# A change to a kernel

A Trainium2 kernel in raw Bass. Each change is traced through the code before it is run; then its result is given, and at the end why.

## The inputs

From the reference program:

~~~python
kernel_name = 'mk_xattn_ffn_d2_seqx_r8_58e187'
~~~

The reference program's inputs, by name, type and shape:

~~~text
x: float32 [32, 64, 256]
ctx_1024: float32 [32, 64, 128]
L0_xattn_Wq: float32 [256, 256]
L0_xattn_bq: float32 [256]
L0_xattn_Wk: float32 [128, 256]
L0_xattn_bk: float32 [256]
L0_xattn_Wv: float32 [128, 256]
L0_xattn_bv: float32 [256]
L0_xattn_Wkv_dca: float32 [128, 512]
L0_xattn_bkv_dca: float32 [512]
L0_xattn_qn_w: float32 [16]
L0_xattn_qn_b: float32 [16]
L0_xattn_kn_w: float32 [16]
L0_xattn_kn_b: float32 [16]
L0_xattn_kn_dca_w: float32 [16]
L0_xattn_kn_dca_b: float32 [16]
L0_xattn_Wo: float32 [256, 256]
L0_xattn_bo: float32 [256]
L0_ffn_gate_w: float32 [256, 768]
L0_ffn_up_w: float32 [256, 768]
L0_ffn_down_w: float32 [768, 256]
L0_ffn_gate_scale: float32 [768]
L0_ffn_up_scale: float32 [768]
L0_ffn_down_scale: float32 [256]
L1_xattn_Wq: float32 [256, 2048]
L1_xattn_Wk: float32 [128, 2048]
L1_xattn_Wv: float32 [128, 2048]
L1_xattn_Wo: float32 [2048, 256]
L1_xattn_gq: float32 [128]
L1_xattn_gk: float32 [128]
L1_ffn_w_gating: float32 [2, 256, 1024]
L1_ffn_w_linear: float32 [1024, 256]
~~~

## The kernel

This version passes the check below. Parts that the changes do not touch are left out, as marked.

~~~python
from contextlib import ExitStack
import numpy as np
import concourse.bass as bass
from concourse import mybir
F32 = mybir.dt.float32
F32R = mybir.dt.float32r
BF16 = mybir.dt.bfloat16
F8 = mybir.dt.float8e4
U32 = mybir.dt.uint32
U16 = mybir.dt.uint16
ALU = mybir.AluOpType
ACT = mybir.ActivationFunctionType
AX = mybir.AxisListType
P = 128
B, S, D, CD = 32, 64, 256, 128
ROWS = B * S
NT = ROWS // P
KD = D // P
PER = P // S
H = 16
LN_EPS = 1e-5
HD0 = D // H
DCA = 16
MAIN = S - DCA
QK_EPS = 1e-6
SCALE0 = HD0 ** -0.5
PAD = 32
GRP = P // PAD
NCH = H // GRP
I0 = 768
J0 = I0 // P
GT = 4
GR = GT * P
NG = NT // GT
DH = 128
RMS_EPS = 1e-5
SCALE1 = DH ** 0.5
HC = 4
TS = H // HC
NP = NT // 2
NS = 2 * TS
PH = 2 * HC
# ... lines 43 to 47 left out
W_CHUNK = 256
W0_CHUNKS = W0_COLS // W_CHUNK
W_PIECE = 1024
W_PIECES = W1_COLS // W_PIECE
NU = NP * NS
W2_CHUNKS = W2_COLS // W_CHUNK
W2_FIRST = 6
ROOTS = [(0, 0, 4), (0, 4, 4), (0, 8, 4), (0, 12, 4)] + [(phase, GT * g, GT) for phase in (1, 2, 3) for g in range(NG)]
def rooted(phase, t):
    return 1 + next(n for n, (p, t0, k) in enumerate(ROOTS) if p == phase and t0 <= t < t0 + k)
E4M3_LEAST = 2.0 ** -6
E4M3_IN_BF16 = 1.5 * 2.0 ** 4
RSQRT_MAGIC = float(0x5F3759DF)
def after(eng, sem, count):
    if isinstance(count, int) and count <= 0:
        return
    eng.wait_ge(sem, count)
def run_steps(first, last, step):
    for i in range(first, last):
        step(i, i % 2)
def run_units(step):
    for i in range(NU + 5):
        step(i, *divmod(i, NS))
def run_groups(steps, step):
    for g in range(NG):
        for j in range(steps):
            step(g, j, j % 2)
def live(i, n):
    return not isinstance(i, int) or 0 <= i < n
def build(nc, A, out):
# ... lines 78 to 81 left out
    root = ExitStack()
    with root:
        def sb(stack, name, shape, dt=F32):
            return stack.enter_context(nc.sbuf_tensor(name, shape, dt))
        def sem(name):
            return root.enter_context(nc.semaphore(name))
        banks = root.enter_context(nc.psum_tensor("banks", [P, 8 * 512], F32))
        bank = [banks[:, 512 * k:512 * (k + 1)] for k in range(8)]
# ... lines 90 to 112 left out
        w1_hi = sb(root, "w1_hi", [P, W1_COLS], F32R)
        w1_lo = sb(root, "w1_lo", [P, W1_COLS], F32R)
        w1_q = [w[:, 0:KD * H * DH].rearrange("p (k n) -> p k n", k=KD) for w in (w1_hi, w1_lo)]
        w1_k = [w[:, KD * H * DH:W1_COLS] for w in (w1_hi, w1_lo)]
        s0 = ExitStack()
        w0 = sb(s0, "w0", [P, W0_COLS], F32R)
        w0_gu = w0[:, 0:KD * 2 * I0].rearrange("p (k s n) -> p k s n", k=KD, s=2)
        w0_down = w0[:, KD * 2 * I0:W0_COLS].rearrange("p (j n) -> p j n", j=J0)
        s0.close()
        m_lo = sb(root, "m_lo", [P, H, D], F32R)
        w2_raw = sb(root, "w2_raw", [P, 2, W_CHUNK])
        sa = ExitStack()
        wq_hi = sb(sa, "wq_hi", [P, KD, D], F32R)
        wq_lo = sb(sa, "wq_lo", [P, KD, D], F32R)
        wkv_hi = sb(sa, "wkv_hi", [P, 2, 2, D], F32R)
        wkv_lo = sb(sa, "wkv_lo", [P, 2, 2, D], F32R)
        bo_bc = sb(sa, "bo_bc", [P, D])
        bqk = sb(sa, "bqk", [P, 2, D])
        bv = sb(sa, "bv", [P, D])
# ... lines 132 to 163 left out
        hid_hi = sb(sf, "hid_hi", [P, 2, GR], F32R)
        hid_lo = sb(sf, "hid_lo", [P, 2, GR], F32R)
        y_tmp = sb(sf, "y_tmp", [P, GT, D])
        above_sa = sb(sf, "above_sa", [P, 4672])
        w1_raw = sb(sf, "w1_raw", [P, W1_COLS])
        f_xhat = sb(sf, "f_xhat", [P, GT, D])
        c_xhat = sb(sf, "c_xhat", [P, GT, D])
        sf.close()
        sm = ExitStack()
        m_hi = sb(sm, "m_hi", [P, H, D], F32R)
        sv = ExitStack()
        wv_raw = w1_raw[:, 0:H * DH].rearrange("p (h n) -> p h n", h=H)
        wo_raw = w1_raw[:, H * DH:H * (DH + D)].rearrange("p (h n) -> p h n", h=H)
        above_y = sb(sv, "above_y", [P, GT, D])
        wvT = sb(sv, "wvT", [P, 4, CD])
        sv.close()
        sc = ExitStack()
        c_ctx = sb(sc, "c_ctx", [P, 2, 2, CD])
        k_ctx = sb(sc, "k_ctx", [P, 2, 2, PER, CD])
# ... lines 183 to 191 left out
        sums = sb(sc, "sums", [P, 2, 2 * HC])
        var1 = sb(sc, "var1", [P, 2 * HC])
        rstd1 = sb(sc, "rstd1", [P, 2, 2 * HC])
        pr = sb(sc, "pr", [P, 2, HC, S])
        pmax = sb(sc, "pmax", [P, HC])
        psums = sb(sc, "psums", [P, HC])
        pinv = sb(sc, "pinv", [P, 2, HC])
        p_n = sb(sc, "p_n", [P, 2, HC, S])
        pT = sb(sc, "pT", [P, HC, P])
        z_hi = sb(sc, "z_hi", [P, 2, HC, P], F32R)
        z_lo = sb(sc, "z_lo", [P, 2, HC, P], F32R)
        sc.close()
        sm.close()
        sd = ExitStack()
        xT8 = sb(sd, "xT8", [P, KD, ROWS], F8)
        d_xhat = sb(sd, "d_xhat", [P, 2, D])
        gate_b = sb(sd, "gate_b", [P, 2, GR], BF16)
        gelu_b = sb(sd, "gelu_b", [P, 2, GR], BF16)
        up_b = sb(sd, "up_b", [P, 2, GR], BF16)
        hid_b = sb(sd, "hid_b", [P, 2, GR], BF16)
# ... lines 212 to 244 left out
        w1_hi_ready, w1_lo_ready = sem("w1_hi_ready"), sem("w1_lo_ready")
        f_xhat_ready, fT_done, fT_hi, fT_lo = sem("f_xhat_ready"), sem("fT_done"), sem("fT_hi"), sem("fT_lo")
        gate_done, up_done, down_done = sem("gate_done"), sem("up_done"), sem("down_done")
        silu_ready, hid_ready, hid_hi_ready, hid_lo_ready = sem("silu_ready"), sem("hid_ready"), sem("hid_hi_ready"), sem("hid_lo_ready")
        f_scaled, f_updated = sem("f_scaled"), sem("f_updated")
        piece_in = [sem(f"piece_in{n}") for n in range(W_PIECES)]
        w2_in = [sem("w2_in0"), sem("w2_in1")]
        w2_magic, w2_added, w2_ready = sem("w2_magic"), sem("w2_added"), sem("w2_ready")
        wvo_in, g_in = sem("wvo_in"), sem("g_in")
        wvT_done, wvT_ready, m_done, m_hi_ready, m_lo_ready = sem("wvT_done"), sem("wvT_ready"), sem("m_done"), sem("m_hi_ready"), sem("m_lo_ready")
        c_ctx_in = [sem("c_ctx_in0"), sem("c_ctx_in1")]
        k_ctx_in = [sem("k_ctx_in0"), sem("k_ctx_in1")]
        g_ready, sums_set = sem("g_ready"), sem("sums_set")
        c_xhat_ready, cxT_done, cxT_hi, cxT_lo = sem("c_xhat_ready"), sem("cxT_done"), sem("cxT_hi"), sem("cxT_lo")
        cT_done, cT_hi, cT_lo = sem("cT_done"), sem("cT_hi"), sem("cT_lo")
        k_done, k_sq_ready, k_sum_ready, k_scaled = sem("k_done"), sem("k_sq_ready"), sem("k_sum_ready"), sem("k_scaled")
        q_done, qT_ready, q_sq_ready, q_sum_ready = sem("q_done"), sem("qT_ready"), sem("q_sq_ready"), sem("q_sum_ready")
        var_ready, root1 = sem("var_ready"), sem("root1")
        s_done = sem("s_done")
        kT_done, kT_ready = sem("kT_done"), sem("kT_ready")
        q_copied, qT_done = sem("q_copied"), sem("qT_done")
        pmax_ready, p_shifted, p_scaled, p_exp, psum_ready, pinv_ready, p_ready = [
            sem(n) for n in ("pmax_ready", "p_shifted", "p_scaled", "p_exp", "psum_ready", "pinv_ready", "p_ready")]
        pT_done, pT_ready = sem("pT_done"), sem("pT_ready")
        z_done, z_hi_ready, z_lo_ready, out_done, c_updated = [
            sem(n) for n in ("z_done", "z_hi_ready", "z_lo_ready", "out_done", "c_updated")]
        d_xhat_ready, dT_done, dT_ready = sem("d_xhat_ready"), sem("dT_done"), sem("dT_ready")
        d_gate_done, d_up_done, d_down_done = sem("d_gate_done"), sem("d_up_done"), sem("d_down_done")
        gate_b_ready, gelu_ready, up_b_ready, hid_b_ready, hid8_ready = [
            sem(n) for n in ("gate_b_ready", "gelu_ready", "up_b_ready", "hid_b_ready", "hid8_ready")]
        h_steps = sem("h_steps")
        d_rounded_y, d_updated = sem("d_rounded_y"), sem("d_updated")
        k_bank = (bank[1], bank[7])
        block = root.enter_context(nc.Block())
        A_FIRST, A_LAST = -1, NT + 2
        GUESS_N, NEWT_N, AFF_N = 4, 12, 4
        LN_N = 1 + GUESS_N
        BIAS_DMAS = 4 + PER * (4 + 2 + 4)
        def clip(n):
            return min(n, NT) if isinstance(n, int) else n
        def newton_steps(eng, done, base, y, half, tmp, first=0, last=NEWT_N):
            for n in range(first, last, 4):
                if n:
                    eng.wait_ge(done, base + n)
                eng.tensor_tensor(tmp, y, y, ALU.mult).then_inc(done, 1)
                eng.wait_ge(done, base + n + 1)
                eng.tensor_tensor(tmp, tmp, half, ALU.mult).then_inc(done, 1)
                eng.wait_ge(done, base + n + 2)
                eng.tensor_tensor(tmp, three_half[:, :].to_broadcast(tmp.shape), tmp, ALU.subtract).then_inc(done, 1)
                eng.wait_ge(done, base + n + 3)
                eng.tensor_tensor(y, y, tmp, ALU.mult).then_inc(done, 1)
        def first_guess(eng, done, base, half, var_sum, scale, eps, y):
            eng.tensor_scalar(half, var_sum, scale * 0.5, eps * 0.5, ALU.mult, ALU.add).then_inc(done, 1)
            eng.tensor_scalar(y, var_sum, scale, eps, ALU.mult, ALU.add).then_inc(done, 1)
            eng.wait_ge(done, base + 2)
            eng.tensor_scalar(y.bitcast(U32), y.bitcast(U32), 1, None, ALU.logical_shift_right).then_inc(done, 1)
            eng.wait_ge(done, base + 3)
            eng.tensor_scalar(y.bitcast(U32), y.bitcast(U32), -1.0, RSQRT_MAGIC, ALU.mult, ALU.add).then_inc(done, 1)
        def weights_in(eng, g, j):
            u, chunks = J0 * g + j, W_PIECE // W_CHUNK
            if u % chunks == 0:
                eng.wait_ge(piece_in[u // chunks], 16)
        def e4m3_magic(eng, done, base, w, magic):
            eng.tensor_scalar(magic.bitcast(U32), w.bitcast(U32), 0x7F800000, None, ALU.bitwise_and).then_inc(done, 1)
            eng.wait_ge(done, base + 1)
            eng.tensor_scalar(magic, magic, E4M3_LEAST, 1.5 * 2.0 ** 20, ALU.max, ALU.mult).then_inc(done, 1)
        def moments(dve, phase, t0, n):
            for t in range(t0, t0 + n):
                dve.wait_ge(row_steps, NT * phase + t + 1)
                dve.bn_aggr(row_stats[:, t, :], row_bn[:, t, :]).then_inc(row_aggr, 1)
        def roots(pool, phase, t0):
            n = rooted(phase, t0)
            tiles = bass.ds(t0, GT)
            pool.wait_ge(row_aggr, NT * phase + t0 + GT)
            pool.tensor_tensor(row_v[:, :], row_stats[:, tiles, 1], row_eps[:, :].to_broadcast([P, GT]), ALU.add).then_inc(row_added, 1)
            pool.wait_ge(row_added, n)
            pool.tensor_tensor(row_rstd[:, tiles, 0], row_v[:, :], minus_half[:, :].to_broadcast([P, GT]), ALU.pow).then_inc(row_ready, 1)
        def bias(eng, dst, src):
            eng.dma_start(dst, src).then_inc(bias_in, 16)
        def bias_rows(eng, b):
            main, dca = slice(b * S, b * S + MAIN), slice(b * S + MAIN, (b + 1) * S)
            for half, name in enumerate(("L0_xattn_bk", "L0_xattn_bv")):
                both = A[name].rearrange("(h two d) -> two h d", two=2, d=HD0)
                heads = slice(half * H // 2, (half + 1) * H // 2)
                bias(eng, bqk[main, 1, :].rearrange("p (h d) -> p h d", d=HD0)[:, heads, :], both[0].partition_broadcast(MAIN))
                bias(eng, bv[main, :].rearrange("p (h d) -> p h d", d=HD0)[:, heads, :], both[1].partition_broadcast(MAIN))
            bias(eng, bqk[dca, 1, :], A["L0_xattn_bkv_dca"][0:D].partition_broadcast(DCA))
            bias(eng, bv[dca, :], A["L0_xattn_bkv_dca"][D:2 * D].partition_broadcast(DCA))
            for dst, name in ((ln_w, "w"), (ln_b, "b")):
                bias(eng, dst[main, 1, :], A["L0_xattn_kn_" + name].partition_broadcast(MAIN))
                bias(eng, dst[dca, 1, :], A["L0_xattn_kn_dca_" + name].partition_broadcast(DCA))
        @block.sync
        def _(sp):
# ... lines 338 to 353 left out
            sp.dma_start(gate_sc[:, :], A["L0_ffn_gate_scale"].rearrange("(j p) -> p j", p=P),
                         allow_slow_non_contiguous=True).then_inc(sc_in, 16)
            sp.dma_start(up_sc[:, :], A["L0_ffn_up_scale"].rearrange("(j p) -> p j", p=P),
                         allow_slow_non_contiguous=True).then_inc(sc_in, 16)
            sp.dma_start(down_sc[:, :], A["L0_ffn_down_scale"].partition_broadcast(P)).then_inc(sc_in, 16)
            def step(i, k):
                t = i + 1
                if live(t, NT) and live(t - 2, NT):
                    sp.wait_ge(xT_done, t - 1)
                    sp.dma_start(a_ctx[:, (k + 1) % 2, :], ctx_dram[t]).then_inc(ctx_in[(k + 1) % 2], 16)
# ... lines 364 to 368 left out
                sp.dma_start(w1_raw[:, cols], wide[piece // 2][:, half]).then_inc(piece_in[piece], 16)
            sp.wait_ge(w1_lo_ready, H * DH // W_CHUNK)
            sp.dma_start(wv_raw, A["L1_xattn_Wv"].rearrange("p (h n) -> p h n", h=H)).then_inc(wvo_in, 16)
            for half in range(2):
                hs = slice(half * H // 2, (half + 1) * H // 2)
                sp.wait_ge(w1_lo_ready, (H * DH + (half + 1) * H // 2 * D) // W_CHUNK)
                sp.dma_start(wo_raw[:, hs, :], A["L1_xattn_Wo"].rearrange("(h p) n -> p h n", p=P)[:, hs, :]).then_inc(wvo_in, 16)
            for n, name in enumerate(("gq", "gk")):
                sp.dma_start(gq_gk[:, n:n + 1], A["L1_xattn_" + name].rearrange("(p n) -> p n", n=1)).then_inc(g_in, 16)
            sp.wait_ge(m_lo_ready, H // 2)
            def load_c(p):
                after(sp, cT_done, p - 1)
                rows = ctx_rows[p * 2 * P:(p + 1) * 2 * P, :].rearrange("(a r) d -> r a d", a=2)
                sp.dma_start(c_ctx[:, p % 2, :, :], rows).then_inc(c_ctx_in[p % 2], 16)
            def load_k(p):
                after(sp, z_done, TS * (p - 1))
                keys = ctx_rows[p * 2 * P:(p + 1) * 2 * P, :].rearrange("(a b r) d -> r a b d", a=2, b=PER)
                for half in range(2):
                    sp.dma_start(k_ctx[half * S:(half + 1) * S, p % 2, :, :, :], keys).then_inc(k_ctx_in[p % 2], 16)
            gu = [A["L1_ffn_w_gating"][s][k * P:(k + 1) * P, :] for k in range(KD) for s in range(2)]
            down = A["L1_ffn_w_linear"].rearrange("(j p) n -> j p n", p=P)
            def load_w2(c):
                per = I1 // W_CHUNK
                part = gu[c // per][:, c % per * W_CHUNK:(c % per + 1) * W_CHUNK] if c < 2 * KD * per else down[c - 2 * KD * per]
                after(sp, w2_ready, c - 1)
                sp.dma_start(w2_raw[:, c % 2, :], part).then_inc(w2_in[c % 2], 16)
# ... lines 395 to 477 left out
            def step(g, j, par):
                u = J0 * g + j
                cols = bass.ds(u * W_CHUNK, W_CHUNK)
                weights_in(pool, g, j)
                pool.wait_ge(w1_hi_ready, u + 1)
                pool.tensor_tensor(w1_lo[:, cols], w1_raw[:, cols], w1_hi[:, cols].bitcast(F32), ALU.subtract).then_inc(w1_lo_ready, 1)
                pool.wait_ge(hid_hi_ready, u + 1)
                after(pool, down_done, u - 1)
                pool.tensor_tensor(hid_lo[:, par, :], hid[:, par, :], hid_hi[:, par, :].bitcast(F32), ALU.subtract).then_inc(hid_lo_ready, 1)
                if j == 3 and g > 0:
                    roots(pool, 2, GT * (g - 1))
# ... lines 489 to 524 left out
        def _(dve):
# ... lines 526 to 530 left out
            def centre(base, views, sums):
                n = len(views)
                for view, total in zip(views, sums):
                    dve.tensor_reduce(total, view, AX.X, ALU.add).then_inc(centred, 1)
                dve.wait_ge(centred, base + n)
                dve.tensor_scalar(qk_mean[:, :], qk_mean[:, :], 1.0 / HD0, None, ALU.mult).then_inc(centred, 1)
                if n > 1:
                    dve.tensor_scalar(qk_half[:, :], qk_half[:, :], 1.0 / HD0, None, ALU.mult).then_inc(centred, 1)
                dve.wait_ge(centred, base + n + (2 if n > 1 else 1))
                for view, total in zip(views, sums):
                    dve.tensor_tensor(view, view, total.unsqueeze(2).to_broadcast(view.shape), ALU.subtract).then_inc(centred, 1)
# ... lines 542 to 555 left out
            def normalised(t, k):
                after(dve, xT_done, t - 1)
                dve.wait_ge(row_ready, rooted(0, t))
                dve.tensor_scalar(a_xhat[:, k, :], x_sb[:, t, :], row_stats[:, t, 0:1], row_rstd[:, t, :],
                                  ALU.subtract, ALU.mult).then_inc(xhat_ready, 1)
            normalised(0, 0)
            def normal(t, to, done, turned):
                phase = 1 if to is f_xhat else 2
                dve.wait_ge(row_ready, rooted(phase, t))
                after(dve, turned, (t - GT) // 2 + 1)
                dve.tensor_scalar(to[:, t % GT, :], x_sb[:, t, :], row_stats[:, t, 0:1], row_rstd[:, t, :],
                                  ALU.subtract, ALU.mult).then_inc(done, 1)
            def lo_of(n, source, hi, done):
                dve.wait_ge(hi, n + 1)
                cols = slice(2 * n * P, 2 * (n + 1) * P)
                dve.tensor_tensor(xT_lo[:, :, cols].rearrange("p k (a n) -> p a k n", a=2), source[:, :].rearrange("p (a k n) -> p a k n", a=2, k=KD),
                                  xT_hi[:, :, cols].bitcast(F32).rearrange("p k (a n) -> p a k n", a=2), ALU.subtract).then_inc(done, 1)
# ... lines 573 to 703 left out
            def group_scaled(g):
                dve.wait_ge(down_done, J0 * (g + 1))
                after(dve, f_updated, 2 * g)
                for b in range(2):
                    two = bank[4 + b][:, :].rearrange("p (r n) -> p r n", r=2)
                    dve.tensor_tensor(y_tmp[:, 2 * b:2 * b + 2, :], two, down_sc[:, :].unsqueeze(1).to_broadcast([P, 2, D]), ALU.mult).then_inc(f_scaled, 1)
            def group_output(g):
                for b in range(2):
                    rows = x_sb[:, GT * g + 2 * b:GT * g + 2 * b + 2, :]
                    dve.wait_ge(f_scaled, 2 * g + b + 1)
                    dve.tensor_tensor(rows, y_tmp[:, 2 * b:2 * b + 2, :], rows, ALU.add).then_inc(f_updated, 1)
                for b in range(2):
                    dve.wait_ge(f_updated, 2 * g + b + 1)
                    for r in range(2):
                        t = GT * g + 2 * b + r
                        dve.bn_stats(row_bn[:, t, :], x_sb[:, t, :]).then_inc(row_steps, 1)
            run_groups(J0, step)
            lo_of(2 * (NG - 2) + 1, bank[7], cxT_hi, cxT_lo)
            group_scaled(NG - 1)
            group_output(NG - 1)
            moments(dve, 2, NT - GT, GT)
            for n in range(H // 2):
                dve.wait_ge(m_hi_ready, n + 1)
                dve.tensor_tensor(m_lo[:, 2 * n:2 * n + 2, :].rearrange("p h n -> p (h n)"), bank[1 + n % 2][:, :],
                                  m_hi[:, 2 * n:2 * n + 2, :].bitcast(F32).rearrange("p h n -> p (h n)"), ALU.subtract).then_inc(m_lo_ready, 1)
            dve.wait_ge(m_lo_ready, H // 2)
            dve.memset(sums[:, :, :], 1.0).then_inc(sums_set, 1)
            dve.wait_ge(sums_set, 1)
            dve.wait_ge(g_in, 2 * 16)
            dve.tensor_tensor(gk_q[:, :], gq_gk[:, 0:1], gq_gk[:, 1:2], ALU.mult).then_inc(g_ready, 1)
            for t in range(NT - GT, NT):
                normal(t, c_xhat, c_xhat_ready, cxT_done)
            for n in range(NT // 2 - 2, NT // 2):
                lo_of(n, bank[6 + n % 2], cxT_hi, cxT_lo)
            def ctx_lo(p, pp):
                dve.wait_ge(cT_hi, p + 1)
                dve.tensor_tensor(c_cT_lo[:, pp, :, :], bank[1][:, 2 * P:4 * P].rearrange("p (a n) -> p a n", a=2),
                                  c_cT_hi[:, pp, :, :].bitcast(F32), ALU.subtract).then_inc(cT_lo, 1)
            ctx_lo(0, 0)
            def step(i, p, s):
                par = i % 2
                if s == 5 and 0 < p <= NP:
                    output(p - 1)
                w = i - 5
                if live(w, NU):
                    dve.wait_ge(z_hi_ready, w + 1)
                    dve.tensor_tensor(z_lo[:, w % 2, :, :].rearrange("p c n -> p (c n)"), bank[4 + w % 2][:, :],
                                      z_hi[:, w % 2, :, :].bitcast(F32).rearrange("p c n -> p (c n)"), ALU.subtract).then_inc(z_lo_ready, 1)
                u = i - 3
                if live(u, NU):
                    dve.wait_ge(p_exp, u + 1)
                    dve.tensor_reduce(psums[:, :], pr[:, 1 - par, :, :], AX.X, ALU.add).then_inc(psum_ready, 1)
                    dve.wait_ge(psum_ready, u + 1)
                    after(dve, p_ready, u - 1)
                    dve.reciprocal(pinv[:, 1 - par, :], psums[:, :]).then_inc(pinv_ready, 1)
                if live(i, NU):
                    dve.wait_ge(k_sq_ready, i + 1)
# ... lines 761 to 773 left out
                if live(u, NU):
# ... lines 775 to 777 left out
                    after(dve, p_ready, u - 1)
                    dve.tensor_tensor(pr[:, par, :, :], s4, pmax[:, :].unsqueeze(2).to_broadcast([P, HC, S]), ALU.subtract).then_inc(p_shifted, 1)
                if live(i, NU):
                    dve.wait_ge(root1, i + 1)
# ... lines 782 to 784 left out
            def output(p):
                dve.wait_ge(out_done, NS * (p + 1))
                tiles = bass.ds(2 * p, 2)
                dve.tensor_tensor(x_sb[:, tiles, :], bank[6][:, :].rearrange("p (a n) -> p a n", a=2), x_sb[:, tiles, :], ALU.add).then_inc(c_updated, 1)
                dve.wait_ge(c_updated, p + 1)
                for a in range(2):
                    dve.bn_stats(row_bn[:, 2 * p + a, :], x_sb[:, 2 * p + a, :]).then_inc(row_steps, 1)
                moments(dve, 3, 2 * p, 2)
            run_units(step)
            output(NP - 1)
            def transposed8(t, k):
                after(dve, dT_done, t - 1)
                dve.wait_ge(row_ready, rooted(3, t))
                dve.tensor_scalar(d_xhat[:, k, :], x_sb[:, t, :], row_stats[:, t, 0:1], row_rstd[:, t, :],
                                  ALU.subtract, ALU.mult).then_inc(d_xhat_ready, 1)
            for t in range(GT):
                transposed8(t, t % 2)
            def step(g, j, par):
                u = J1 * g + j
                if j < GT and live(g + 1, NG):
                    transposed8(GT * (g + 1) + j, j % 2)
                if live(u - 1, NG * J1):
                    hidden8(u - 1, 1 - par)
                if j == 2 and live(g - 1, NG):
                    group_output8(g - 1)
            def hidden8(u, par):
# ... lines 811 to 820 left out
                after(dve, d_down_done, u - 1)
                dve.tensor_tensor(hid8[:, par, :], h_sum[:, :], h_magic_b[:, :], ALU.subtract).then_inc(hid8_ready, 1)
            def group_output8(g):
                for b in range(2):
                    if b == 0:
                        dve.wait_ge(d_down_done, J1 * (g + 1))
                    after(dve, d_updated, GT * g + 2 * b)
                    two = bank[4 + b][:, :].rearrange("p (r n) -> p r n", r=2)
                    rows = x_sb[:, bass.ds(GT * g + 2 * b, 2), :]
                    dve.tensor_copy(y_b[:, :, :], two).then_inc(d_rounded_y, 1)
                    dve.wait_ge(d_rounded_y, 2 * g + b + 1)
                    dve.tensor_tensor(rows, y_b[:, :, :], rows, ALU.add).then_inc(d_updated, 2)
# ... lines 833 to 836 left out
        def _(act):
# ... lines 838 to 848 left out
            def hi_of(n, source, turned, done):
                act.wait_ge(turned, n + 1)
                cols = slice(2 * n * P, 2 * (n + 1) * P)
                act.activation(xT_hi[:, :, cols].rearrange("p k (a n) -> p a k n", a=2), source[:, :].rearrange("p (a k n) -> p a k n", a=2, k=KD), ACT.Copy).then_inc(done, 1)
            def step(i, k):
                par, nxt = k % 2, (k + 1) % 2
                t = i + 1
                if live(t, NT):
                    act.wait_ge(xT_done, t + 1)
                    after(act, v_done, t - 1)
                    act.activation(a_xT_hi[:, nxt, :, :], bank[0][:, 0:D].rearrange("p (k n) -> p k n", k=KD), ACT.Copy).then_inc(xT_hi_ready, 1)
                    keys = bank[0][:, D:D + P].rearrange("p (b s) -> p b s", b=PER)
                    for seg, (lo, hi) in enumerate(((0, MAIN), (MAIN, S))):
                        act.activation(a_cT_hi[:, nxt, seg, :, :, lo:hi],
                                       keys[:, :, lo:hi].unsqueeze(2).to_broadcast([P, PER, 2, hi - lo]), ACT.Copy).then_inc(xT_hi_ready, 1)
                t = i - 1
                if live(t, NT):
# ... lines 866 to 869 left out
                if live(t, NT):
                    act.wait_ge(o_done, t + 1)
                    after(act, oT_done, t)
                    act.activation(o_rows[:, :], bank[7][:, 0:D], ACT.Copy).then_inc(o_rows_ready, 1)
                    act.wait_ge(oT_done, t + 1)
                    after(act, y_done, t)
                    act.activation(oT[:, :, :].rearrange("p k n -> p (k n)"), bank[7][:, D:2 * D], ACT.Copy).then_inc(o_evac, 1)
                t = i
                if live(t, NT):
                    act.wait_ge(t_done, t + 1)
                    after(act, s_group, GRP * t)
                    for s in range(2):
                        act.activation(qkT[:, s, :, :].rearrange("p c n -> p (c n)"), bank[3 + s][:, :], ACT.Copy).then_inc(t_evac, 1)
                t = i + 1
                if live(t, NT):
# ... lines 885 to 888 left out
                if live(t, NT):
                    act.wait_ge(pt_done, t + 1)
                    after(act, o_done, t)
                    for s in range(2):
                        act.activation(probT[:, 4 * s:4 * s + 4, :].rearrange("p c n -> p (c n)"), bank[3 + s][:, :], ACT.Copy).then_inc(pt_evac, 1)
                if i == NT:
                    for n in range(2):
                        hi_of(n, bank[n], fT_done, fT_hi)
            run_steps(A_FIRST, A_LAST, step)
            def hidden_hi(u, par):
                act.wait_ge(hid_ready, u + 1)
                after(act, down_done, u - 1)
                act.activation(hid_hi[:, par, :], hid[:, par, :], ACT.Copy).then_inc(hid_hi_ready, 1)
            def step(g, j, par):
                u = J0 * g + j
# ... lines 904 to 913 left out
                cols = bass.ds(u * W_CHUNK, W_CHUNK)
                act.activation(w1_hi[:, cols], w1_raw[:, cols], ACT.Copy).then_inc(w1_hi_ready, 1)
            run_groups(J0, step)
            hidden_hi(NG * J0 - 1, 1)
            for n in range(H // 2):
                if n % 2 == 0:
                    act.wait_ge(wvT_done, n // 2 + 1)
                    after(act, m_done, n)
                    act.activation(wvT[:, :, :].rearrange("p h n -> p (h n)"), bank[0][:, :], ACT.Copy).then_inc(wvT_ready, 1)
                act.wait_ge(m_done, n + 1)
                act.activation(m_hi[:, 2 * n:2 * n + 2, :].rearrange("p h n -> p (h n)"), bank[1 + n % 2][:, :], ACT.Copy).then_inc(m_hi_ready, 1)
            for n in range(NT // 2 - 2, NT // 2):
                hi_of(n, bank[6 + n % 2], cxT_done, cxT_hi)
            def ctx_hi(p, pp):
                act.wait_ge(cT_done, p + 1)
                act.activation(c_cT_hi[:, pp, :, :].rearrange("p a n -> p (a n)"), bank[1][:, 2 * P:4 * P], ACT.Copy).then_inc(cT_hi, 1)
            ctx_hi(0, 0)
            act.wait_ge(g_ready, 1)
            def step(i, p, s):
                par = i % 2
                w = i - 5
                if live(w, NU):
                    act.wait_ge(z_done, w // 2 + 1)
                    after(act, out_done, w - 1)
                    act.activation(z_hi[:, w % 2, :, :].rearrange("p c n -> p (c n)"), bank[4 + w % 2][:, :], ACT.Copy).then_inc(z_hi_ready, 1)
                u = i - 3
                if live(u, NU):
                    act.wait_ge(p_scaled, u + 1)
                    act.activation(pr[:, 1 - par, :, :], pr[:, 1 - par, :, :], ACT.Exp, scale=SCALE1).then_inc(p_exp, 1)
                if live(i, NU):
                    act.wait_ge(k_done, i + 1)
                    after(act, k_sum_ready, i)
                    act.activation(k_sq[:, :, :].rearrange("p h n -> p (h n)"), k_bank[par][:, :], ACT.Square).then_inc(k_sq_ready, 1)
                    act.wait_ge(q_done, i + 1)
                    after(act, qT_done, i)
                    act.activation(q_rows[:, :, :].rearrange("p h n -> p (h n)"), bank[0][:, :], ACT.Copy).then_inc(q_copied, 1)
                    after(act, q_sum_ready, i)
                    act.activation(q_sq[:, :, :].rearrange("p h n -> p (h n)"), bank[0][:, :], ACT.Square).then_inc(q_sq_ready, 1)
                u = i - 1
                if live(u, NU):
                    act.wait_ge(kT_done, u + 1)
                    after(act, s_done, u - 1)
                    act.activation(kT[:, 1 - par, :, :].rearrange("p h n -> p (h n)"), bank[2][:, :], ACT.Copy, scale=gk_q[:, :]).then_inc(kT_ready, 1)
                u = i - 3
                if live(u, NU):
                    act.wait_ge(pT_done, u + 1)
                    after(act, z_done, u // 2)
                    act.activation(pT[:, 2 * (u % 2):2 * (u % 2) + 2, :].rearrange("p c n -> p (c n)"), k_bank[1 - par][:, 0:HC // 2 * P], ACT.Copy).then_inc(pT_ready, 1)
                if s == 5 and live(i + 3, NU):
                    ctx_hi(p + 1, (p + 1) % 2)
                if live(i, NU):
                    act.wait_ge(qT_done, i + 1)
                    after(act, s_done, i - 1)
                    act.activation(qT[:, par, :, :].rearrange("p h n -> p (h n)"), bank[2][:, :], ACT.Copy).then_inc(qT_ready, 1)
            run_units(step)
            def transposed_evac(t, k):
                act.wait_ge(dT_done, t + 1)
                act.activation(xT8[:, :, bass.ds(t * P, P)], bank[6 + k][:, 0:D].rearrange("p (k n) -> p k n", k=KD), ACT.Copy, saturate=False).then_inc(dT_ready, 1)
            for t in range(GT):
                transposed_evac(t, t % 2)
            def step(g, j, par):
                u = J1 * g + j
                act.wait_ge(d_gate_done, u + 1)
                after(act, gelu_ready, u - 1)
                act.activation(gate_b[:, par, :], bank[par][:, :], ACT.Copy).then_inc(gate_b_ready, 1)
                act.wait_ge(d_up_done, u + 1)
                after(act, hid_b_ready, u - 1)
                act.activation(up_b[:, par, :], bank[2 + par][:, :], ACT.Copy).then_inc(up_b_ready, 1)
                if live(u - 1, NG * J1):
                    gelu(u - 1, 1 - par)
                if 1 <= j <= GT and live(g + 1, NG):
                    transposed_evac(GT * (g + 1) + j - 1, (j - 1) % 2)
            def gelu(u, par):
                act.wait_ge(gate_b_ready, u + 1)
                after(act, hid_b_ready, u - 1)
                act.activation(gelu_b[:, par, :], gate_b[:, par, :], ACT.Gelu_apprx_tanh).then_inc(gelu_ready, 1)
            run_groups(J1, step)
            gelu(NG * J1 - 1, 1)
        def three(out_, w, v, start, stop, last_of=None):
            (wh, wl), (vh, vl) = w, v
            nc.tensor.matmul(out_, wh, vh, start=start, stop=False)
            nc.tensor.matmul(out_, wh, vl, start=False, stop=False)
            return nc.tensor.matmul(out_, wl, vh, start=False, stop=stop)
        def each_once(cT):
            return cT.rearrange("p b c s -> p (b c s)")[:, S:3 * S]
        @block.tensor
        def _(pe):
# ... lines 1001 to 1003 left out
            def turned(n, to, source, ready, done, free):
                pe.wait_ge(ready, 2 * n + 2)
                if free is not None:
                    pe.wait_ge(*free)
                for a in range(2):
                    for kk in range(KD):
                        last = nc.tensor.transpose(to[:, (a * KD + kk) * P:(a * KD + kk + 1) * P], source[:, (2 * n + a) % GT, kk * P:(kk + 1) * P], ident[:, :])
                last.then_inc(done, 1)
# ... lines 1012 to 1103 left out
            def down(g, j, par):
                u = J0 * g + j
                pe.wait_ge(hid_lo_ready, u + 1)
                if j == 0:
                    after(pe, f_scaled, 2 * g)
                for r in range(GT):
                    for n, part in enumerate((hid_hi, hid_lo)):
                        last = nc.tensor.matmul(bank[4 + r // 2][:, (r % 2) * D:(r % 2 + 1) * D],
                                                part[:, par, r * P:(r + 1) * P], w0_down[:, j, :],
                                                start=j == 0 and n == 0 and r % 2 == 0,
                                                stop=j == J0 - 1 and n == 1, skip_group_check=True)
                last.then_inc(down_done, 1)
# ... lines 1116 to 1139 left out
            down(NG - 1, J0 - 1, 1)
            pe.wait_ge(wvo_in, 3 * 16)
            for n in range(H // 2):
                if n % 2 == 0:
                    after(pe, wvT_ready, n // 2)
                    for hh in range(4):
                        last = nc.tensor.transpose(bank[0][:, hh * P:(hh + 1) * P], wv_raw[:, 2 * n + hh, :], ident[:, :])
                    last.then_inc(wvT_done, 1)
                    pe.wait_ge(wvT_ready, n // 2 + 1)
                after(pe, m_lo_ready, n - 1)
                for e in range(2):
                    h = 2 * n + e
                    last = nc.tensor.matmul(bank[1 + n % 2][:, e * D:(e + 1) * D], wvT[:, h % 4, :], wo_raw[:, h, :], start=True, stop=True)
                last.then_inc(m_done, 1)
            pe.wait_ge(m_lo_ready, H // 2)
            for n in range(NT // 2 - 2, NT // 2):
                turned(n, bank[6 + n % 2], c_xhat, c_xhat_ready, cxT_done, (cxT_lo, n - 1))
            pe.wait_ge(cxT_lo, NT // 2)
            def ctx_T(p, pp):
                pe.wait_ge(c_ctx_in[pp], 8 * (p - pp) + 16)
                for a in range(2):
                    last = nc.tensor.transpose(bank[1][:, (2 + a) * P:(3 + a) * P], c_ctx[:, pp, a, :], ident[:, :])
                last.then_inc(cT_done, 1)
            ctx_T(0, 0)
            def step(i, p, s):
# ... lines 1165 to 1167 left out
                if live(i, NU):
# ... lines 1169 to 1172 left out
                    three(k_bank[par][:, :], (c_cT_hi[:, p % 2, a, :], c_cT_lo[:, p % 2, a, :]),
                          (w1_k[0][:, cols], w1_k[1][:, cols]), True, True).then_inc(k_done, 1)
                    after(pe, q_sq_ready, i)
                    rows = bass.ds((2 * p + a) * P, P)
                    for kk in range(KD):
                        last = three(bank[0][:, :], (xT_hi[:, kk, rows], xT_lo[:, kk, rows]),
                                     (w1_q[0][:, kk, cols], w1_q[1][:, kk, cols]), kk == 0, kk == KD - 1)
                    last.then_inc(q_done, 1)
                w = i - 5
                if live(w, NU):
                    k, odd = divmod(w, 2)
                    pe.wait_ge(z_lo_ready, w + 1)
                    if w % NS == 0:
                        after(pe, c_updated, w // NS)
                    za = k // 2 % 2
                    for c in range(HC):
                        h = PH * (k % 2) + 2 * c + odd
                        for m, (z, mm) in enumerate(((z_hi, m_hi), (z_hi, m_lo), (z_lo, m_hi))):
                            last = nc.tensor.matmul(bank[6][:, za * D:(za + 1) * D], z[:, odd, c, :], mm[:, h, :],
                                                    start=w % NS == 0 and c == 0 and m == 0,
                                                    stop=w % TS == TS - 1 and c == HC - 1 and m == 2, skip_group_check=True)
                    last.then_inc(out_done, 1)
                u = i - 1
                if live(u, NU):
                    pe.wait_ge(k_scaled, u + 1)
                    pe.wait_ge(qT_ready, u + 1)
                    for n in range(HC):
                        last = nc.tensor.transpose(bank[2][:, n * P:(n + 1) * P], k_sc[:, 1 - par, n, :], ident[:, :])
                    last.then_inc(kT_done, 1)
                if s == 5 and live(i + 3, NU):
# ... lines 1203 to 1222 left out
                    pe.wait_ge(q_copied, i + 1)
                    after(pe, kT_ready, i)
                    for n in range(HC):
                        last = nc.tensor.transpose(bank[2][:, n * P:(n + 1) * P], q_rows[:, n, :], ident[:, :])
                    last.then_inc(qT_done, 1)
                k, odd = divmod(i - 4, 2)
                if not odd and 0 <= k < NU // 2:
                    zp, za = k // TS, k // 2 % 2
                    pe.wait_ge(pT_ready, 2 * k + 2)
                    after(pe, z_lo_ready, 2 * k)
                    if k % TS == 0:
                        pe.wait_ge(k_ctx_in[zp % 2], 32 * (zp // 2 + 1))
                    for b in range(PER):
                        q = slice(b * S, (b + 1) * S)
                        for half in range(2):
                            rows = slice(half * S, (half + 1) * S)
                            last = nc.tensor.matmul(bank[4 + half][:, :].rearrange("p (c n) -> p c n", n=P)[:, :, q],
                                                    k_ctx[rows, zp % 2, za, b, :], pT[rows, :, q], start=True, stop=True)
                    last.then_inc(z_done, 1)
            run_units(step)
            pe.wait_ge(w2_ready, W2_CHUNKS)
            def transposed8(t, k):
                pe.wait_ge(d_xhat_ready, t + 1)
                after(pe, dT_ready, t - 1)
                for kk in range(KD):
                    last = nc.tensor.transpose(bank[6 + k][:, kk * P:(kk + 1) * P], d_xhat[:, k, kk * P:(kk + 1) * P], ident[:, :])
                last.then_inc(dT_done, 1)
            for t in range(GT):
                transposed8(t, t % 2)
            def down8(g, j, par):
                u = J1 * g + j
                pe.wait_ge(hid8_ready, u + 1)
                if j == 0:
                    after(pe, d_updated, GT * g)
                for r in range(GT):
                    last = nc.tensor.matmul(bank[4 + r // 2][:, (r % 2) * D:(r % 2 + 1) * D],
                                            hid8[:, par, r * P:(r + 1) * P], w2_down[:, j, :],
                                            start=j == 0 and r % 2 == 0, stop=j == J1 - 1, skip_group_check=True)
                last.then_inc(d_down_done, 1)
# ... lines 1262 to 1281 left out
INPUTS = ["x", "ctx_1024"] + ["L0_xattn_" + n for n in (
# ... lines 1283 to 1286 left out
def kernel(**inputs):
# ... lines 1288 to 1291 left out
    for name in INPUTS:
        a = np.ascontiguousarray(inputs[name])
        arrays["in_" + name] = a
        dram[name] = nc.dram_tensor("in_" + name, a.shape, mybir.dt.from_np(a.dtype), kind="ExternalInput").ap()
    out = nc.dram_tensor("out_x", (B, S, D), F32, kind="ExternalOutput").ap()
# ... lines 1297 to 1300 left out
~~~

## The check

Each version is built for the chip and then run in the instruction-level simulator with its race detector on. The run must end, and the outputs must be finite and agree with the reference within bounds. A version can fail by a data race, a semaphore race, a deadlock, NaN or inf, wrong values, a read of memory that it has not written, or a refusal by the build. The simulator fills memory that was never written with NaN and refuses most reads of bytes that still belong to an earlier tile.

## Change 1, to the kernel above

~~~diff
--- before.py
+++ after.py
@@ -119,7 +119,7 @@
         w0_gu = w0[:, 0:KD * 2 * I0].rearrange("p (k s n) -> p k s n", k=KD, s=2)
         w0_down = w0[:, KD * 2 * I0:W0_COLS].rearrange("p (j n) -> p j n", j=J0)
         s0.close()
-        m_lo = sb(root, "m_lo", [P, H, D], F32R)
+        w0_room = sb(root, "w0_room", [P, H, D])
         w2_raw = sb(root, "w2_raw", [P, 2, W_CHUNK])
         sa = ExitStack()
         wq_hi = sb(sa, "wq_hi", [P, KD, D], F32R)
@@ -170,7 +170,7 @@
         c_xhat = sb(sf, "c_xhat", [P, GT, D])
         sf.close()
         sm = ExitStack()
-        m_hi = sb(sm, "m_hi", [P, H, D], F32R)
+        m = sb(sm, "m", [P, H, D])
         sv = ExitStack()
         wv_raw = w1_raw[:, 0:H * DH].rearrange("p (h n) -> p h n", h=H)
         wo_raw = w1_raw[:, H * DH:H * (DH + D)].rearrange("p (h n) -> p h n", h=H)
@@ -198,8 +198,7 @@
         pinv = sb(sc, "pinv", [P, 2, HC])
         p_n = sb(sc, "p_n", [P, 2, HC, S])
         pT = sb(sc, "pT", [P, HC, P])
-        z_hi = sb(sc, "z_hi", [P, 2, HC, P], F32R)
-        z_lo = sb(sc, "z_lo", [P, 2, HC, P], F32R)
+        z = sb(sc, "z", [P, 2, HC, P])
         sc.close()
         sm.close()
         sd = ExitStack()
@@ -251,7 +250,7 @@
         w2_in = [sem("w2_in0"), sem("w2_in1")]
         w2_magic, w2_added, w2_ready = sem("w2_magic"), sem("w2_added"), sem("w2_ready")
         wvo_in, g_in = sem("wvo_in"), sem("g_in")
-        wvT_done, wvT_ready, m_done, m_hi_ready, m_lo_ready = sem("wvT_done"), sem("wvT_ready"), sem("m_done"), sem("m_hi_ready"), sem("m_lo_ready")
+        wvT_done, wvT_ready, m_done, m_ready = sem("wvT_done"), sem("wvT_ready"), sem("m_done"), sem("m_ready")
         c_ctx_in = [sem("c_ctx_in0"), sem("c_ctx_in1")]
         k_ctx_in = [sem("k_ctx_in0"), sem("k_ctx_in1")]
         g_ready, sums_set = sem("g_ready"), sem("sums_set")
@@ -266,8 +265,8 @@
         pmax_ready, p_shifted, p_scaled, p_exp, psum_ready, pinv_ready, p_ready = [
             sem(n) for n in ("pmax_ready", "p_shifted", "p_scaled", "p_exp", "psum_ready", "pinv_ready", "p_ready")]
         pT_done, pT_ready = sem("pT_done"), sem("pT_ready")
-        z_done, z_hi_ready, z_lo_ready, out_done, c_updated = [
-            sem(n) for n in ("z_done", "z_hi_ready", "z_lo_ready", "out_done", "c_updated")]
+        z_done, z_ready, out_done, c_updated = [
+            sem(n) for n in ("z_done", "z_ready", "out_done", "c_updated")]
         d_xhat_ready, dT_done, dT_ready = sem("d_xhat_ready"), sem("dT_done"), sem("dT_ready")
         d_gate_done, d_up_done, d_down_done = sem("d_gate_done"), sem("d_up_done"), sem("d_down_done")
         gate_b_ready, gelu_ready, up_b_ready, hid_b_ready, hid8_ready = [
@@ -375,7 +374,7 @@
                 sp.dma_start(wo_raw[:, hs, :], A["L1_xattn_Wo"].rearrange("(h p) n -> p h n", p=P)[:, hs, :]).then_inc(wvo_in, 16)
             for n, name in enumerate(("gq", "gk")):
                 sp.dma_start(gq_gk[:, n:n + 1], A["L1_xattn_" + name].rearrange("(p n) -> p n", n=1)).then_inc(g_in, 16)
-            sp.wait_ge(m_lo_ready, H // 2)
+            sp.wait_ge(m_ready, H // 2)
             def load_c(p):
                 after(sp, cT_done, p - 1)
                 rows = ctx_rows[p * 2 * P:(p + 1) * 2 * P, :].rearrange("(a r) d -> r a d", a=2)
@@ -722,11 +721,7 @@
             group_scaled(NG - 1)
             group_output(NG - 1)
             moments(dve, 2, NT - GT, GT)
-            for n in range(H // 2):
-                dve.wait_ge(m_hi_ready, n + 1)
-                dve.tensor_tensor(m_lo[:, 2 * n:2 * n + 2, :].rearrange("p h n -> p (h n)"), bank[1 + n % 2][:, :],
-                                  m_hi[:, 2 * n:2 * n + 2, :].bitcast(F32).rearrange("p h n -> p (h n)"), ALU.subtract).then_inc(m_lo_ready, 1)
-            dve.wait_ge(m_lo_ready, H // 2)
+            dve.wait_ge(m_ready, H // 2)
             dve.memset(sums[:, :, :], 1.0).then_inc(sums_set, 1)
             dve.wait_ge(sums_set, 1)
             dve.wait_ge(g_in, 2 * 16)
@@ -744,11 +739,6 @@
                 par = i % 2
                 if s == 5 and 0 < p <= NP:
                     output(p - 1)
-                w = i - 5
-                if live(w, NU):
-                    dve.wait_ge(z_hi_ready, w + 1)
-                    dve.tensor_tensor(z_lo[:, w % 2, :, :].rearrange("p c n -> p (c n)"), bank[4 + w % 2][:, :],
-                                      z_hi[:, w % 2, :, :].bitcast(F32).rearrange("p c n -> p (c n)"), ALU.subtract).then_inc(z_lo_ready, 1)
                 u = i - 3
                 if live(u, NU):
                     dve.wait_ge(p_exp, u + 1)
@@ -921,7 +911,7 @@
                     after(act, m_done, n)
                     act.activation(wvT[:, :, :].rearrange("p h n -> p (h n)"), bank[0][:, :], ACT.Copy).then_inc(wvT_ready, 1)
                 act.wait_ge(m_done, n + 1)
-                act.activation(m_hi[:, 2 * n:2 * n + 2, :].rearrange("p h n -> p (h n)"), bank[1 + n % 2][:, :], ACT.Copy).then_inc(m_hi_ready, 1)
+                act.activation(m[:, 2 * n:2 * n + 2, :].rearrange("p h n -> p (h n)"), bank[1 + n % 2][:, :], ACT.Copy).then_inc(m_ready, 1)
             for n in range(NT // 2 - 2, NT // 2):
                 hi_of(n, bank[6 + n % 2], cxT_done, cxT_hi)
             def ctx_hi(p, pp):
@@ -935,7 +925,7 @@
                 if live(w, NU):
                     act.wait_ge(z_done, w // 2 + 1)
                     after(act, out_done, w - 1)
-                    act.activation(z_hi[:, w % 2, :, :].rearrange("p c n -> p (c n)"), bank[4 + w % 2][:, :], ACT.Copy).then_inc(z_hi_ready, 1)
+                    act.activation(z[:, w % 2, :, :].rearrange("p c n -> p (c n)"), bank[4 + w % 2][:, :], ACT.Copy).then_inc(z_ready, 1)
                 u = i - 3
                 if live(u, NU):
                     act.wait_ge(p_scaled, u + 1)
@@ -1146,12 +1136,12 @@
                         last = nc.tensor.transpose(bank[0][:, hh * P:(hh + 1) * P], wv_raw[:, 2 * n + hh, :], ident[:, :])
                     last.then_inc(wvT_done, 1)
                     pe.wait_ge(wvT_ready, n // 2 + 1)
-                after(pe, m_lo_ready, n - 1)
+                after(pe, m_ready, n - 1)
                 for e in range(2):
                     h = 2 * n + e
                     last = nc.tensor.matmul(bank[1 + n % 2][:, e * D:(e + 1) * D], wvT[:, h % 4, :], wo_raw[:, h, :], start=True, stop=True)
                 last.then_inc(m_done, 1)
-            pe.wait_ge(m_lo_ready, H // 2)
+            pe.wait_ge(m_ready, H // 2)
             for n in range(NT // 2 - 2, NT // 2):
                 turned(n, bank[6 + n % 2], c_xhat, c_xhat_ready, cxT_done, (cxT_lo, n - 1))
             pe.wait_ge(cxT_lo, NT // 2)
@@ -1181,16 +1171,15 @@
                 w = i - 5
                 if live(w, NU):
                     k, odd = divmod(w, 2)
-                    pe.wait_ge(z_lo_ready, w + 1)
+                    pe.wait_ge(z_ready, w + 1)
                     if w % NS == 0:
                         after(pe, c_updated, w // NS)
                     za = k // 2 % 2
                     for c in range(HC):
                         h = PH * (k % 2) + 2 * c + odd
-                        for m, (z, mm) in enumerate(((z_hi, m_hi), (z_hi, m_lo), (z_lo, m_hi))):
-                            last = nc.tensor.matmul(bank[6][:, za * D:(za + 1) * D], z[:, odd, c, :], mm[:, h, :],
-                                                    start=w % NS == 0 and c == 0 and m == 0,
-                                                    stop=w % TS == TS - 1 and c == HC - 1 and m == 2, skip_group_check=True)
+                        last = nc.tensor.matmul(bank[6][:, za * D:(za + 1) * D], z[:, odd, c, :], m[:, h, :],
+                                                start=w % NS == 0 and c == 0,
+                                                stop=w % TS == TS - 1 and c == HC - 1, skip_group_check=True)
                     last.then_inc(out_done, 1)
                 u = i - 1
                 if live(u, NU):
@@ -1229,7 +1218,7 @@
                 if not odd and 0 <= k < NU // 2:
                     zp, za = k // TS, k // 2 % 2
                     pe.wait_ge(pT_ready, 2 * k + 2)
-                    after(pe, z_lo_ready, 2 * k)
+                    after(pe, z_ready, 2 * k)
                     if k % TS == 0:
                         pe.wait_ge(k_ctx_in[zp % 2], 32 * (zp // 2 + 1))
                     for b in range(PER):
~~~

### Trace

1. Hunks in order.
 - Root `m_lo` (F32R) becomes `w0_room` (F32, same shape).
 - `m_hi` becomes `m` (F32).
 - `z_hi` and `z_lo` become one `z` (F32).
 - `m_hi_ready, m_lo_ready` become `m_ready`; `z_hi_ready, z_lo_ready` become `z_ready`.
 - Sync queue: the wait before `load_c`/`load_k` moves from `m_lo_ready` 8 to `m_ready` 8.
 - Vector: the loop writing `m_lo` from banks 1 and 2 goes, and its closing wait becomes `m_ready` 8. In the unit step the `z_lo` subtract from banks 4 and 5 goes.
 - Scalar: the copies write `m` and `z`, incrementing `m_ready` and `z_ready`.
 - Tensor: the waits are renamed, and three matmuls per head into bank 6 become one.

2. Space. `m_lo` was 16·256·4 = 16384 bytes per partition, and `w0_room` is the same. With J0 = 6, `w0` holds 2·2·768 + 6·256 = 4608 columns, 18432 bytes. `w0_room` plus `w2_raw` (2·256·4 = 2048) is 18432, so later bases stay put. `m` equals `m_hi` in size. `z` takes 4096 bytes where the pair took 8192, at the end of `sc`. Nothing grows or shifts.

3. Are the operands legal? `z[:, odd, c, :]` is F32 [128,128] and `m[:, h, :]` is F32 [128,256]. The `wvT` by `wo_raw` matmul already pairs F32 with F32. The output is 256 fp32 columns, half of bank 6. Scalar copies PSUM to SBUF in F32. The names `m` and `z` used to be loop locals in the Tensor step and now resolve to the outer tensors; part of that step is left out, and no printed line rebinds them. Every `m` head is written (n = 0..7, two heads each) before `pe.wait_ge(m_ready, H // 2)` passes.

4. Accumulation in bank 6. The start is at w % 8 == 0 and c == 0. Under the bank-wide clearing of written-bits that the Trainium skill describes for PSUM, one start per eight units clears both halves. The second half (za = 1, w = 4) then finds clear bits and overwrites. The removed `m == 0` condition was the first of the three products, so the first write still carries the start. Values remain a full F32 product.

5. Banks 1 and 2 in the `m` loop. n = 0 and 1: `after(pe, m_ready, n - 1)` does not wait, and the banks differ. n = 2: waits for 1, so Scalar's copy of n = 0 out of bank 1 is complete. n = 7: waits for 6, covering the copy of n = 5 out of bank 2. Vector no longer reads these banks. `wvT` is rewritten at n = 4 behind `after(act, m_done, n)` = 4, when the four matmul rounds that read it are done. This is closed.

6. Banks 4 and 5, and `z`. Tensor writes pair k after `z_ready` 2k: at k = 1 that is 2, meaning the copies of units 0 and 1 finished. Scalar rewrites `z` slot w % 2 after `out_done` w - 1: at w = 2 that is 1, so the matmuls of unit 0 are done; at w = 31 it is 30. The reader waits for `z_ready` w + 1. No Vector reader of `z` or of these banks in the unit phase is left.

7. Waits removed from Vector. `z_hi_ready` w + 1 gave it knowledge of Scalar's progress. The remaining Vector accesses have their own waits: `p_exp`, `p_ready`, `k_sq_ready`, `root1`, and `out_done` before bank 6. Part of the step is left out and cannot be checked.

8. Sync wait. The old `m_lo_ready` was incremented by Vector, in a loop placed after `group_scaled(NG - 1)`, `group_output(NG - 1)` and `moments(...)`. Reaching 8 therefore meant that Vector had passed its last use of `y_tmp`. The new `m_ready` is incremented by Scalar. Question: does it still imply that Vector is past `y_tmp`?

9. What do the first loads overwrite? `c_ctx` and `k_ctx` open `sc`, directly above `m`, 16384 bytes past the `sm` base. In `sf`, `y_tmp` follows `hid_lo` (4096), `hid_hi` (4096) and whatever the left-out lines allocate before them; `hid` is used as a two-slot GR-wide F32 buffer, and a silu buffer of like size would make 16384. `sv` confirms this reading: it places `above_y`, of exactly `y_tmp`'s shape [P, GT, D], between `m` and `wvT`, to keep Scalar's `wvT` write off those bytes. So `y_tmp` sits 16384 to 20480 bytes past the base. `c_ctx` (2·2·128·4 = 2048) covers its first half, and `k_ctx` (4096) covers its second half and 2048 bytes beyond.

10. Chain behind `m_ready` 8. Scalar waits for `m_done` and `wvT_done`. Tensor's `m` loop waits for `wvo_in` 48, `wvT_ready` and `m_ready`. It follows `down(NG - 1, J0 - 1, 1)`, whose `hid_lo_ready` 24 reaches back to Vector's hidden unit 23. `wvo_in` rests on `w1_lo_ready` 24 from the Pool queue; Pool's last root wait at g = 3 is for group 2. Tensor's `f_scaled` wait in `down` at g = 3 is 6, which is groups 0 to 2.

11. Group 3 on Vector. `group_scaled(3)` waits for `down_done` 24, then writes `y_tmp`; `group_output(3)` reads `y_tmp[:, 2 * b:2 * b + 2, :]` and increments `f_updated` to 7 and 8. No printed line on Tensor, Scalar or Pool before `m_ready` 8 waits for `f_scaled` 8, `f_updated` 8, or the `row_steps` and `row_aggr` of group 3. Tensor's first dependence on them is `turned(n = 6)`, through `c_xhat_ready`, after the `m` loop.

12. Can `load_c(0)` be held elsewhere? `after(sp, cT_done, p - 1)` with p = 0 passes at -1, and so does `after(sp, z_done, TS * (p - 1))`. The call site is left out; the printed helpers add no other wait. `c_ctx` slot 0 is the first 1024 bytes of the `y_tmp` range, so the first DMA and Vector's last `y_tmp` accesses are unordered. In time, eight rounds of `m` may well outlast Vector's few instructions, but that is duration rather than order.

13. Other uses of the moved wait. Vector's `memset(sums)` follows its own `y_tmp` work, and `m_ready` 8 implies Tensor has finished with `wv_raw`, `wo_raw` and `wvT`. `w2_raw` lies over `w0`, whose last reader is Tensor's final `down`, behind `m_done`. Both hold.

14. Forecast. Renaming, accumulation and slot reuse hold. The fault expected first is the DMA into `c_ctx`/`k_ctx` against Vector's group 3 `y_tmp` accesses, an ordering the Vector-side increment used to supply. The residual doubt is the left-out `sf` head and the left-out load call site. A data race report is the likely outcome.

Verdict before the run: it fails with a data race (chance of passing: 19 in 100).

### Result

The version failed with a data race.

~~~text
RaceCondition: Single-core race (core 0)
WRITE(c_ctx) without proper synchronization with prior op READ(y_tmp) which is DVE instruction #683, but this WRITE is only synchronized with DVE instructions through #678. The current op is SDMA packets on HWDGE queue of SP (qSPDynamicHW) engines 0,1,2,3,4,5,6,7,8,9,10,11,12,13,14,15 (#50 on engine 0).
Prior Instruction I-3260 : DVE TensorTensor wait:S[f_scaled]>=7 out=[dt.float32@x_sb_set+3072:[[4096, 128], [1, 512]]] in=[dt.float32@y_tmp_set:[[1024, 128], [1, 512]], dt.float32@x_sb_set+3072:[[4096, 128], [1, 512]]] op=AluOpType.add  update:S[f_updated]++1
Current Instruction I-120 :  SP DMACopy wait:S[m_ready]>=8 out=[dt.float32@c_ctx_set:[[512, 128], [128, 2], [1, 128]]] in=[dt.float32@in_ctx_1024_set:[[128, 128], [16384, 2], [1, 128]]] queue=qSPDynamicHW mode=Copy oob_is_err=True cce_op=AluOpType.bypass single_packet=False ant_dge_precooked=True  update:S[c_ctx_in0]+=16
~~~

## Trying a fix

Steps 8 to 12 found it: `c_ctx_in0` marks `load_c(0)`, released by `S[m_ready]>=8`; DVE #683, waiting `S[f_scaled]>=7`, is `group_output(3)` at b = 0, while order reaches only #678. Sync lacks `f_updated` 8, the final count, covering both `y_tmp` halves before either load.

~~~diff
--- before.py
+++ after.py
@@ -376,4 +376,5 @@
                 sp.dma_start(gq_gk[:, n:n + 1], A["L1_xattn_" + name].rearrange("(p n) -> p n", n=1)).then_inc(g_in, 16)
             sp.wait_ge(m_ready, H // 2)
+            sp.wait_ge(f_updated, 2 * NG)
             def load_c(p):
                 after(sp, cT_done, p - 1)
~~~

With NG = 4, `group_output` raises `f_updated` eight times, so the wait counts every increment and covers all `y_tmp` reads. Vector reaches the eighth before its own `m_ready` wait and needs no later Sync load for it, so no cycle forms. Space is unchanged. The main doubt is an order that `z_lo_ready` or `m_lo_ready` gave to left-out Tensor or Pool lines; the printed waits on `cxT_lo` and `k_scaled` make that less likely. Chance of passing: 82 in 100.

The patched version passed the check.

The run confirms that `f_updated` 8 closes the reported race and that no second fault shows in the simulator; the patched version was not run on a chip. It cures the fault. By the layout of step 9 it orders slightly more than `load_c(0)` needs, since that load now waits for the b = 1 add too. The count of eight rests on left-out calls of `group_output` for groups 0 to 2; the printed waits for `2 * g + b + 1` agree with it. `c_ctx_in0` serves every even p, so `S[m_ready]>=8`, not `c_ctx_in0` alone, identifies `load_c(0)`.

## Why change 1 failed

The deciding rule is that a write which reuses bytes must be ordered, directly or through other waits, after the last accesses to their old contents; the Trainium skill's architecture overview calls unsynced concurrent access by independent engines a real hazard. Before the change, the `bn_stats` waits on `f_updated` and Vector's queue order put the adds before the `m_lo_ready` increments that Sync awaited. On a chip an add could read context data in place of `y_tmp` values; the changed version was not run on one.

The trace in hindsight. The forecast was right. Steps 8 and 11 decided it, and both hold.

Step 9 guessed the left-out head of `sf` from `above_y`; the message settles that `c_ctx` meets the first half of `y_tmp`. Step 12 rested on a left-out call site; I-120, with its wait on `m_ready`, settles it for `load_c(0)`. The overlap of `k_ctx` with the second half is likely, but no message names it. The trace named no separate second fault, and the run of the patched version showed none.

To carry over. When a change moves a wait from one engine's semaphore to another's, list what else the old increment proved finished, on its own queue and through the waits before it, above all the last accesses to bytes that later work reuses. Then check that the remaining waits still imply each of them.
